# A change to a kernel

A Trainium2 kernel in Tile. Each change is traced through the code before it is run; then its result is given, and at the end why.

## The inputs

From the reference program:

~~~python
kernel_name = 'mk_seq_postln_d1_jaxref_r4_3487b8'
~~~

The reference program's inputs, by name, type and shape:

~~~text
L0_attn_x: float32 [8, 512, 256]
L0_attn_c_attn_w: float32 [768, 256]
L0_attn_c_attn_b: float32 [768]
L0_attn_q2l_w: float32 [32, 16]
L0_attn_q2l_b: float32 [32]
L0_attn_kv2l_w: float32 [32, 16]
L0_attn_kv2l_b: float32 [32]
L0_attn_l2o_w: float32 [16, 32]
L0_attn_l2o_b: float32 [16]
L0_attn_wqk_w: float32 [32, 32]
L0_attn_wqk_b: float32 [32]
L0_attn_cproj_w: float32 [256, 256]
L0_attn_cproj_b: float32 [256]
L0_ffn_norm_g: float32 [256]
L0_ffn_norm_b: float32 [256]
L0_ffn_slot_g: float32 [256]
L0_ffn_slot_b: float32 [256]
L0_ffn_scale: float32 [1]
L0_ffn_slot_embeds: float32 [16, 64, 256]
L0_ffn_Wg: float32 [16, 256, 512]
L0_ffn_bg: float32 [16, 512]
L0_ffn_Wu: float32 [16, 256, 512]
L0_ffn_bu: float32 [16, 512]
L0_ffn_Wd: float32 [16, 512, 256]
L0_ffn_bd: float32 [16, 256]
~~~

## The kernel

This version passes the check below.

~~~python
from contextlib import ExitStack, contextmanager
import numpy as np
import concourse.bass as bass
import concourse.tile as tile
from concourse import mybir
from concourse.masks import make_identity
from concourse._compat import with_exitstack
F32 = mybir.dt.float32
F32R = mybir.dt.float32r
BF16 = mybir.dt.bfloat16
AF = mybir.ActivationFunctionType
ALU = mybir.AluOpType
AX = mybir.AxisListType
PSUM = bass.MemoryType.PSUM
DRAM = bass.MemoryType.DRAM
P = 128
T = 512
C = 256
H = 16
HD = 16
L = 32
E = 16
S = 64
F = 512
NS = E * S
NB = T // P
EPS = 1e-5
SCALE = L ** -0.5
NEG = -1.0e30
OFF = (0, 512, 1024, 896)
VW = HD + 1
class Bufs:
    def __init__(self, pool, **bufs):
        self.pool, self.bufs = pool, bufs
    def tile(self, shape, dt=F32, tag=None, name=None):
        return self.pool.tile(shape, dt, tag=tag, name=name or tag, bufs=self.bufs.get(tag, 1))
def merge(streams):
    live = []
    for span, steps in streams:
        steps = list(steps)
        if steps:
            live.append([span[0], (span[1] - span[0]) / len(steps), steps])
    while live:
        s = min(live, key=lambda v: v[0])
        s[2].pop(0)()
        s[0] += s[1]
        if not s[2]:
            live.remove(s)
@with_exitstack
def tile_block(ctx: ExitStack, tc: tile.TileContext, a, out):
    nc = tc.nc
    x_in = a["x"]
    B = x_in.shape[0]
    psum = {}
    @contextmanager
    def psum_banks(**bufs):
        with tc.tile_pool(name="pp", bufs=1, space=PSUM) as pp:
            psum["pool"] = Bufs(pp, **bufs)
            yield
    def ps1(shape, name, tag="m"):
        return psum["pool"].tile(shape, F32, tag=tag, name=name)
    @contextmanager
    def sbuf(name, side=None, **bufs):
        with tc.tile_pool(name=name, bufs=1, side=side) as p:
            yield Bufs(p, **bufs)
    def enter(cm):
        return ctx.enter_context(cm)
    def split(hi, lo, src, lo_eng=None):
        nc.scalar.copy(hi, src)
        (lo_eng or nc.vector).tensor_tensor(lo, src, hi.bitcast(F32), ALU.subtract)
    def mm3(ps, a_hl, b_hl, first, last):
        (ah, al), (bh, bl) = a_hl, b_hl
        nc.tensor.matmul(ps, ah, bh, start=first, stop=False)
        nc.tensor.matmul(ps, ah, bl, start=False, stop=False)
        nc.tensor.matmul(ps, al, bh, start=False, stop=last)
    dp = Bufs(enter(tc.tile_pool(name="dp", bufs=1, space=DRAM)), qk_d=4)
    cp = enter(sbuf("cp"))
    ident = cp.tile([P, P], F32, "ident")
    make_identity(nc, ident)
    neghalf = cp.tile([P, 8], F32, "neghalf")
    nc.gpsimd.memset(neghalf, -0.5)
    bg_c = cp.tile([P, E * 4], F32, "bg_c")
    bu_c = cp.tile([P, E * 4], F32, "bu_c")
    def layernorm_stats(pool, src, n, tag):
        mv = pool.tile([P, n, 2], F32, tag + "mv")
        for i in range(n):
            st = pool.tile([P, 6], F32, tag + "st")
            nc.vector.bn_stats(st, src[:, i, :])
            nc.vector.bn_aggr(mv[:, i, :], st)
        rs = pool.tile([P, n], F32, tag + "rs")
        nc.gpsimd.tensor_scalar(rs, mv[:, :, 1], EPS, None, ALU.add)
        nc.gpsimd.tensor_tensor(rs, rs, neghalf[:, :n], ALU.pow)
        return mv, rs
    def normalise(dst, src, n, mv, rs):
        for i in range(n):
            nc.vector.tensor_scalar(
                dst[:, i, :], src[:, i, :], mv[:, i, 0:1], rs[:, i : i + 1], ALU.subtract, ALU.mult
            )
    x1_d = [dp.tile([P, NB, C], F32, f"x1_{b}") for b in range(B)]
    ec_d = [dp.tile([P, 8, T], F32, f"ec_{b}") for b in range(B)]
    se_pool = tc.tile_pool(name="sp", bufs=1, side="right")
    sep = Bufs(se_pool.__enter__())
    se = [sep.tile([P, 2, NS], F32R, f"se{i}") for i in range(2)]
    g_b = sep.tile([P, C], F32, "g_b")
    b_b = sep.tile([P, C], F32, "b_b")
    att = ExitStack()
    ac = att.enter_context(sbuf("ac"))
    att.enter_context(psum_banks(m=3, s1=2, s2=2, pv=1))
    identb = ac.tile([P, P], BF16, "identb")
    make_identity(nc, identb)
    maskb = ac.tile([P, P], BF16, "maskb")
    nc.gpsimd.memset(maskb, 0.0)
    nc.gpsimd.affine_select(
        out=maskb, in_=maskb, pattern=[[-1, P]], compare_op=ALU.is_ge, fill=NEG, base=0, channel_multiplier=1
    )
    cosT = ac.tile([P, T], F32, "cosT")
    sinT = ac.tile([P, T], F32, "sinT")
    wq = [ac.tile([P, 2, 2 * C], F32R, f"wq{i}") for i in range(2)]
    wk = [ac.tile([P, 2, 2 * C], F32R, f"wk{i}") for i in range(2)]
    wv = [ac.tile([P, 2, C], F32R, f"wv{i}") for i in range(2)]
    wo = [ac.tile([P, 2, C], F32R, f"wo{i}") for i in range(2)]
    qb_c = ac.tile([P, 4], F32, "qb_c")
    kb_c = ac.tile([P, 4], F32, "kb_c")
    wqkb_c = ac.tile([P, 1], F32, "wqkb_c")
    M1 = ac.tile([P, P], F32, "M1")
    M2 = ac.tile([P, P], F32, "M2")
    JT = ac.tile([P, P], F32, "JT")
    bo_b = ac.tile([P, C], F32, "bo_b")
    with sbuf("setup") as sp:
        def small(src, shape, name):
            t = sp.tile(shape, F32, name)
            nc.sync.dma_start(t, src)
            return t
        cw = small(a["c_attn_w"].rearrange("(n p) c -> p n c", p=P), [P, 6, C], "cw")
        q2l = small(a["q2l_w"], [L, HD], "q2l")
        kv2l = small(a["kv2l_w"], [L, HD], "kv2l")
        l2o = small(a["l2o_w"], [HD, L], "l2o")
        bm16 = small(a["bm16"], [P, 8], "bm16")
        bm32 = small(a["bm32"], [P, 4], "bm32")
        wqk = small(a["wqk_w"], [L, L], "wqk")
        Jm = small(a["j"], [P, P], "Jm")
        nc.sync.dma_start(JT, a["jt"])
        nc.sync.dma_start(cosT, a["cos"])
        nc.sync.dma_start(sinT, a["sin"])
        cproj = small(a["cproj_w"].rearrange("(n p) c -> p n c", p=P), [P, 2, C], "cproj")
        cpb = small(a["cproj_b"].partition_broadcast(P), [P, C], "cpb")
        cb = sp.tile([P, 6], F32, "cb")
        nc.scalar.dma_start(cb, a["c_attn_b"].rearrange("(n p) -> p n", p=P), allow_slow_non_contiguous=True)
        def column(src, n, name, t=None):
            if t is None:
                t = sp.tile([P, 1], F32, name)
            for i in range(P // n):
                nc.scalar.dma_start(t[i * n : (i + 1) * n, :], src.rearrange("(p o) -> p o", o=1))
            return t
        q2lb_c = column(a["q2l_b"], L, "q2lb_c")
        kv2lb_c = column(a["kv2l_b"], L, "kv2lb_c")
        column(a["wqk_b"], L, "wqkb", wqkb_c)
        kvb = sp.tile([L, 1], F32, "kvb")
        nc.scalar.dma_start(kvb, a["kv2l_b"].rearrange("(p o) -> p o", o=1))
        l2ob = sp.tile([HD, 1], F32, "l2ob")
        nc.scalar.dma_start(l2ob, a["l2o_b"].rearrange("(p o) -> p o", o=1))
        def tiled(src, k, rep, n, name):
            t = sp.tile([k, rep, n], F32, name)
            nc.vector.tensor_copy(t, src.unsqueeze(1).to_broadcast([k, rep, n]))
            return t.rearrange("k r n -> k (r n)")
        def blockdiag(lhs, rhs, n, mask, dst):
            nh = mask.shape[1]
            pt = ps1([P, n], "bd_p")
            nc.tensor.matmul(pt, lhs, rhs, start=True, stop=True)
            rep = sp.tile([P, n], F32, f"{dst.tensor.name}_r")
            nc.vector.tensor_copy(rep, pt)
            nc.vector.tensor_tensor(
                dst.rearrange("p (h n) -> p h n", n=n),
                rep.unsqueeze(1).to_broadcast([P, nh, n]),
                mask.unsqueeze(2).to_broadcast([P, nh, n]),
                ALU.mult,
            )
            return dst
        i32 = ident[:L, :L]
        BDq = blockdiag(tiled(q2l, L, 8, HD, "q2l_t"), i32, L, bm16, sp.tile([P, C], F32, "BDq"))
        kv_t = tiled(kv2l, L, 8, HD, "kv_t")
        BDk = blockdiag(kv_t, i32, L, bm16, sp.tile([P, C], F32, "BDk"))
        for dst, BD, base, bcol, lb in ((wq, BDq, 0, qb_c, q2lb_c), (wk, BDk, 2, kb_c, kv2lb_c)):
            for cc in range(2):
                pt = ps1([P, 2 * C], "wp")
                for hf in range(2):
                    nc.tensor.matmul(
                        pt[:, hf * C : (hf + 1) * C],
                        cw[:, base + hf, cc * P : (cc + 1) * P],
                        BD,
                        start=True,
                        stop=True,
                    )
                split(dst[0][:, cc, :], dst[1][:, cc, :], pt)
            pt = ps1([P, 4], "wbp")
            for j in range(4):
                nc.tensor.matmul(
                    pt[:, j : j + 1],
                    BD[:, (j % 2) * P : (j % 2 + 1) * P],
                    cb[:, base + j // 2 : base + j // 2 + 1],
                    start=True,
                    stop=True,
                )
            nc.vector.tensor_scalar(bcol, pt, lb, None, ALU.add)
        pt = ps1([L, HD], "l2op")
        nc.tensor.transpose(pt, l2o, ident[:HD, :HD])
        l2oT = sp.tile([L, HD], F32, "l2oT")
        nc.vector.tensor_copy(l2oT, pt)
        BDg = blockdiag(kv_t, l2oT, HD, bm16, sp.tile([P, P], F32, "BDg"))
        for cc in range(2):
            pt = ps1([P, C], "wvp")
            for hf in range(2):
                nc.tensor.matmul(
                    pt[:, hf * P : (hf + 1) * P], cw[:, 4 + hf, cc * P : (cc + 1) * P], BDg, start=True, stop=True
                )
            split(wv[0][:, cc, :], wv[1][:, cc, :], pt)
        blockdiag(tiled(wqk, L, 4, L, "wqk_t"), i32, L, bm32, M1)
        pt = ps1([P, P], "m2p")
        nc.tensor.matmul(pt, Jm, M1, start=True, stop=True)
        nc.vector.tensor_copy(M2, pt)
        l2oT8 = tiled(l2oT, L, 8, HD, "l2oT8")
        i16 = tiled(ident[:HD, :HD], HD, 8, HD, "i16")
        pt = ps1([P, 2], "cvp")
        for hf in range(2):
            col = pt[:, hf : hf + 1]
            nc.tensor.matmul(col, BDg, cb[:, 4 + hf : 5 + hf], start=True, stop=False)
            nc.tensor.matmul(col, l2oT8, kvb, start=False, stop=False)
            nc.tensor.matmul(col, i16, l2ob, start=False, stop=True)
        cv = sp.tile([P, 2], F32, "cv")
        nc.vector.tensor_copy(cv, pt)
        woT = sp.tile([P, 2, C], F32, "woT")
        for cc in range(2):
            pt = ps1([P, C], "cpp")
            for n in range(2):
                nc.tensor.transpose(pt[:, n * P : (n + 1) * P], cproj[:, n, cc * P : (cc + 1) * P], ident)
            nc.vector.tensor_copy(woT[:, cc, :], pt)
            split(wo[0][:, cc, :], wo[1][:, cc, :], woT[:, cc, :])
        pt = ps1([P, C], "bop")
        for cc in range(2):
            nc.tensor.matmul(
                pt, cv[:, cc : cc + 1].to_broadcast([P, P]), woT[:, cc, :], start=(cc == 0), stop=(cc == 1)
            )
        nc.vector.tensor_tensor(bo_b, pt, cpb, ALU.add)
    ap = att.enter_context(
        sbuf("ap", xt=2, xT0=2, xT1=2, V=2, y=2, rc=2, rs=2, qkhl=3, Q3=3, mx=2, nm=2, nr=2, pr=3, rz=2, lnmv=2, lnst=2,
             lnrs=2)
    )
    k3s = []
    for i in range(3):
        k3 = ap.tile([98, 4, T], F32R, f"K3_{i}")
        nc.gpsimd.memset(k3[96:98].bitcast(F32), 1.0)
        k3s.append(k3)
    seq = {}
    stacks = {}
    def load(b):
        xt = ap.tile([P, NB, C], F32, "xt")
        nc.sync.dma_start(xt, x_in[b].rearrange("(n p) c -> p n c", p=P))
        seq[b] = {"xt": xt}
    def transposed(src, hl, cc):
        pt = ps1([P, T], "xtp")
        for n in range(NB):
            nc.tensor.transpose(pt[:, n * P : (n + 1) * P], src[:, n, cc * P : (cc + 1) * P], ident)
        split(hl[0][:, cc, :], hl[1][:, cc, :], pt)
    def prologue(b):
        s = seq[b]
        xt = s["xt"]
        s["xT"] = xT = [ap.tile([P, 2, T], F32R, f"xT{i}") for i in range(2)]
        yield lambda: transposed(xt, xT, 0)
        yield lambda: transposed(xt, xT, 1)
        s["V"] = V = ap.tile([P, NB, H, VW], F32, "V")
        s["y"] = ap.tile([P, NB, C], F32, "y")
        def values(n2):
            if n2 == 0:
                nc.gpsimd.tensor_tensor(xt, xt, bo_b.unsqueeze(1).to_broadcast([P, NB, C]), ALU.add)
                nc.gpsimd.memset(V[:, :, :, HD : HD + 1], 1.0)
            pt = ps1([P, 2, C], "vp")
            for i in range(2):
                n = n2 * 2 + i
                blk = slice(n * P, (n + 1) * P)
                for cc in range(2):
                    mm3(pt[:, i, :], [t[:, cc, blk] for t in xT], [t[:, cc, :] for t in wv], cc == 0, cc == 1)
            nc.scalar.copy(V[:, n2 * 2 : n2 * 2 + 2, :, :HD], pt.rearrange("p n (h d) -> p n h d", d=HD))
        yield lambda: values(0)
        yield lambda: values(1)
    def project(g):
        b, j = divmod(g, 4)
        xT = seq[b]["xT"]
        Q3 = ap.tile([98, 4, T], F32R, "Q3")
        K3 = k3s[g % len(k3s)]
        stacks[g] = Q3, K3
        for w, bcol in ((wq, qb_c), (wk, kb_c)):
            st = {}
            def latent(cc, w=w, bcol=bcol, st=st):
                if cc == 0:
                    st["pt"] = ps1([P, T], "qkp")
                pt = st["pt"]
                mm3(pt, [t[:, cc, j * P : (j + 1) * P] for t in w], [t[:, cc, :] for t in xT], cc == 0, cc == 1)
                if cc == 1:
                    st["c"] = ap.tile([P, T], F32, "rc")
                    st["s"] = ap.tile([P, T], F32, "rs")
                    nc.vector.scalar_tensor_tensor(st["s"], pt, bcol[:, j : j + 1], sinT, ALU.add, ALU.mult)
                    nc.vector.scalar_tensor_tensor(st["c"], pt, bcol[:, j : j + 1], cosT, ALU.add, ALU.mult)
            def rotate(w=w, st=st):
                pr = ps1([P, T], "ropep")
                o = ap.tile([P, 2, T], F32R, "qkhl")
                if w is wq:
                    nc.tensor.matmul(pr, M2, st["s"], start=True, stop=False)
                    nc.tensor.matmul(pr, M1, st["c"], start=False, stop=True)
                    nc.scalar.activation(o[:, 0, :], pr, AF.Identity, bias=wqkb_c)
                    nc.vector.scalar_tensor_tensor(
                        o[:, 1, :], pr, wqkb_c, o[:, 0, :].bitcast(F32), ALU.add, ALU.subtract
                    )
                else:
                    nc.tensor.matmul(pr, JT, st["s"], start=True, stop=True)
                    nc.vector.tensor_tensor(st["c"], pr, st["c"], ALU.add)
                    nc.scalar.copy(o[:, 0, :], st["c"])
                    nc.gpsimd.tensor_tensor(o[:, 1, :], st["c"], o[:, 0, :].bitcast(F32), ALU.subtract)
                d = dp.tile([2, L, 4, T], F32, "qk_d")
                for i in range(2):
                    nc.sync.dma_start(d[i].rearrange("l h t -> h l t"), o[:, i, :].bitcast(F32))
                both = d.rearrange("i l h t -> (i l) h t")
                if w is wq:
                    nc.sync.dma_start(Q3[0:64].bitcast(F32), both)
                    nc.sync.dma_start(Q3[64:96].bitcast(F32), d[0])
                else:
                    nc.sync.dma_start(K3[0:32].bitcast(F32), d[0])
                    nc.sync.dma_start(K3[32:96].bitcast(F32), both)
            yield lambda f=latent: f(0)
            yield lambda f=latent: f(1)
            yield rotate
    def pass1(g):
        Q3, K3 = stacks[g]
        mx = ap.tile([P, 4, NB], F32, "mx")
        def block(qb, h0, nh):
            n = (qb + 1) * P
            pt = ps1([P, nh, n], "s1", tag="s1")
            for i in range(nh):
                nc.tensor.matmul(
                    pt[:, i, :], Q3[0:96, h0 + i, qb * P : (qb + 1) * P], K3[0:96, h0 + i, :n], start=True, stop=False
                )
                nc.tensor.matmul(pt[:, i, qb * P :], identb, maskb, start=False, stop=True)
            nc.vector.tensor_reduce(mx[:, h0 : h0 + nh, qb], pt, AX.X, ALU.max)
        for qb in range(NB):
            nh = (4, 2, 1, 1)[qb]
            for h0 in range(0, 4, nh):
                yield lambda v=(qb, h0, nh): block(*v)
        def finish():
            nm = ap.tile([P, 2, 4, NB], F32R, "nm")
            nc.vector.tensor_scalar(nm[:, 0], mx, -1.0, None, ALU.mult)
            nc.vector.scalar_tensor_tensor(nm[:, 1], mx, -1.0, nm[:, 0].bitcast(F32), ALU.mult, ALU.subtract)
            pt = ps1([32, P], "nmp")
            nc.tensor.transpose(pt, nm.rearrange("p i h q -> p (i h q)").bitcast(F32), ident)
            nr = ap.tile([32, P], F32R, "nr")
            nc.vector.tensor_copy(nr, pt)
            for i in range(2):
                nc.sync.dma_start(
                    Q3[96 + i : 97 + i].rearrange("o h (q t) -> o (h q) t", t=P).bitcast(F32),
                    nr[i * 16 : (i + 1) * 16, :].bitcast(F32),
                )
        yield finish
    probs = {}
    def pass2(g, hp):
        Q3, K3 = stacks[g]
        pr = probs[g, hp] = ap.tile([P, 2, 1280], F32, "pr")
        st = {}
        def block(i, k):
            h = hp * 2 + i
            if k == 0:
                if i == 0:
                    st["pm"] = ps1([P, 2, C], "s2m", tag="s2")
                parts, dst = ((2, st["pm"][:, i, :]),), pr[:, :, 1024:]
                pt = st["pm"] if i == 1 else None
            elif k == 1:
                pt = ps1([P, T], "s2a", tag="s2")
                parts, dst = ((0, pt),), pr[:, i, :512]
            else:
                pt = ps1([P, T], "s2b", tag="s2")
                parts, dst = ((1, pt[:, :384]), (3, pt[:, 384:])), pr[:, i, 512:1024]
            for kb, o in parts:
                nc.tensor.matmul(o, K3[:, h, kb * P : (kb + 1) * P], Q3[:, h, kb * P :], start=True, stop=True)
            if pt is not None:
                nc.scalar.activation(dst, pt, AF.Exp, scale=SCALE)
        for i, k in ((0, 0), (1, 0), (0, 1), (0, 2), (1, 1), (1, 2)):
            yield lambda v=(i, k): block(*v)
        def causal():
            for kb in (2, 0, 1, 3):
                blk = pr[:, :, OFF[kb] : OFF[kb] + P]
                nc.gpsimd.affine_select(
                    out=blk,
                    in_=blk,
                    pattern=[[0, 2], [1, P]],
                    compare_op=ALU.is_ge,
                    fill=0.0,
                    base=0,
                    channel_multiplier=-1,
                )
        yield causal
    def pv(g, hp):
        b, j = divmod(g, 4)
        V, y = seq[b]["V"], seq[b]["y"]
        pr = probs.pop((g, hp))
        st = {}
        def block(qb, i):
            if "po" not in st:
                st["po"] = ps1([P, NB, 2, VW], "pv", tag="pv")
            po = st["po"]
            for kb in range(qb + 1):
                o = OFF[kb] + (qb - kb) * P
                nc.tensor.matmul(
                    po[:, qb, i, :],
                    pr[:, i, o : o + P],
                    V[:, kb, j * 4 + hp * 2 + i, :],
                    start=(kb == 0),
                    stop=(kb == qb),
                )
            if (qb, i) == (NB - 1, 1):
                rz = ap.tile([P, NB, 2], F32, "rz")
                nc.vector.reciprocal(rz, po[:, :, :, HD])
                c0 = (j * 4 + hp * 2) * HD
                nc.vector.tensor_tensor(
                    y[:, :, c0 : c0 + 2 * HD].rearrange("p q (h d) -> p q h d", d=HD),
                    po[:, :, :, :HD],
                    rz.unsqueeze(3).to_broadcast([P, NB, 2, HD]),
                    ALU.mult,
                )
        for qb in range(NB):
            for i in range(2):
                yield lambda v=(qb, i): block(*v)
    def epilogue(b):
        s = seq.pop(b)
        y, xb = s["y"], s["xt"]
        yT = [ap.tile([P, 2, T], F32R, f"yT{i}") for i in range(2)]
        yield lambda: transposed(y, yT, 0)
        yield lambda: transposed(y, yT, 1)
        def outproj(n2):
            pt = ps1([P, 2, C], "op")
            for i in range(2):
                blk = slice((n2 * 2 + i) * P, (n2 * 2 + i + 1) * P)
                for cc in range(2):
                    mm3(pt[:, i, :], [t[:, cc, blk] for t in yT], [t[:, cc, :] for t in wo], cc == 0, cc == 1)
            nc.vector.tensor_tensor(xb[:, n2 * 2 : n2 * 2 + 2, :], pt, xb[:, n2 * 2 : n2 * 2 + 2, :], ALU.add)
        yield lambda: outproj(0)
        yield lambda: outproj(1)
        def norm():
            mv, rs = layernorm_stats(ap, xb, NB, "ln")
            x1 = ap.tile([P, NB, C], F32, "x1")
            normalise(x1, xb, NB, mv, rs)
            nc.sync.dma_start(x1_d[b], x1)
        yield norm
    def slot_prep():
        sg = ap.tile([P, C], F32, "sg")
        sb = ap.tile([P, C], F32, "sb")
        sc_c = ap.tile([P, 1], F32, "sc_c")
        def first():
            nc.sync.dma_start(sg, a["slot_g"].partition_broadcast(P))
            nc.sync.dma_start(sb, a["slot_b"].partition_broadcast(P))
            nc.sync.dma_start(sc_c, a["scale"].partition_broadcast(P))
            nc.sync.dma_start(g_b, a["norm_g"].partition_broadcast(P))
            nc.sync.dma_start(b_b, a["norm_b"].partition_broadcast(P))
            for dst, name in ((bg_c, "bg"), (bu_c, "bu")):
                t = ap.tile([E * 4, P], F32, name + "_s")
                nc.sync.dma_start(t, a[name].rearrange("e (n f) -> (e n) f", f=P))
                pt = ps1([P, E * 4], name + "_p")
                nc.tensor.transpose(pt, t, ident[: E * 4, : E * 4])
                nc.vector.tensor_copy(dst, pt)
        yield first
        def pair(k):
            sr = ap.tile([P, 2, C], F32, "sr")
            rows = a["slot_embeds"].rearrange("e s d -> (e s) d").rearrange("(n p) d -> p n d", p=P)
            nc.sync.dma_start(sr, rows[:, 2 * k : 2 * k + 2, :])
            mv, rs = layernorm_stats(ap, sr, 2, "se")
            normalise(sr, sr, 2, mv, rs)
            nc.gpsimd.tensor_tensor(sr, sr, sg.unsqueeze(1).to_broadcast([P, 2, C]), ALU.mult)
            nc.gpsimd.tensor_tensor(sr, sr, sb.unsqueeze(1).to_broadcast([P, 2, C]), ALU.add)
            nc.vector.tensor_scalar(sr, sr, sc_c, None, ALU.mult)
            pt = ps1([P, 2, 2 * P], "sep")
            for dc in range(2):
                for i in range(2):
                    nc.tensor.transpose(
                        pt[:, dc, i * P : (i + 1) * P], sr[:, i, dc * P : (dc + 1) * P], ident
                    )
            sl = slice(k * 2 * P, (k + 1) * 2 * P)
            split(se[0][:, :, sl], se[1][:, :, sl], pt)
        for k in range(4):
            yield lambda k=k: pair(k)
    def steps(*gens):
        for g in gens:
            yield from g
    load(0)
    merge([((0, 1), prologue(0))])
    G = 4 * B
    for g in range(G + 3):
        b, j = divmod(g, 4)
        if j == 0 and b + 1 < B:
            load(b + 1)
        streams = []
        if 0 <= g - 2 < G:
            streams.append(((0.0, 1.0), steps(pass2(g - 2, 0), pass2(g - 2, 1))))
        if g < G:
            streams.append(((0.0, 0.5), project(g)))
        if j == 2 and b + 1 < B:
            streams.append(((0.5, 1.0), prologue(b + 1)))
        if 0 <= g - 1 < G:
            streams.append(((0.1, 0.75), pass1(g - 1)))
        late = [pv(g - 3, 1)] if 0 <= g - 3 < G else []
        if late and (g - 3) % 4 == 3:
            late.append(epilogue((g - 3) // 4))
        if late:
            streams.append(((0.0, 0.5), steps(*late)))
        if 0 <= g - 2 < G:
            streams.append(((0.6, 1.0), pv(g - 2, 0)))
        if g == 3:
            streams.append(((0.0, 1.0), slot_prep()))
        merge(streams)
    att.close()
    qp = enter(sbuf("qp", q=5))
    wstack = ExitStack()
    wp = wstack.enter_context(sbuf("wp", w=4))
    slots = [None] * 4
    def expert_weights(e):
        ws = []
        for name, n in (("Wg", 2), ("Wu", 2), ("Wd", 4)):
            t = wp.tile([P, n, 2 * F // n], F32, "w")
            nc.sync.dma_start(t, a[name][e].rearrange("(n p) f -> p n f", p=P))
            ws.append(t)
        return ws
    with psum_banks(m=3, lp=3, ed=2), sbuf(
        "rp", x1=1, xh0=2, xh1=2, xnT0=2, xnT1=2, lt=2, rm=2, nms=2, sums=2, ed0=2, ed1=2, ex=2, rz1=2, mn=2, lnmv=2,
        lnst=2, lnrs=2,
    ) as rp:
        def prepare(b):
            r = {}
            def norm():
                x1 = rp.tile([P, NB, C], F32, "x1")
                nc.sync.dma_start(x1, x1_d[b])
                mv, rs = layernorm_stats(rp, x1, NB, "ln")
                normalise(x1, x1, NB, mv, rs)
                nc.gpsimd.tensor_tensor(x1, x1, g_b.unsqueeze(1).to_broadcast([P, NB, C]), ALU.mult)
                nc.gpsimd.tensor_tensor(x1, x1, b_b.unsqueeze(1).to_broadcast([P, NB, C]), ALU.add)
                r["xh"] = [rp.tile([P, NB, C], F32R, f"xh{i}") for i in range(2)]
                split(r["xh"][0], r["xh"][1], x1, nc.gpsimd)
                r["xn"] = x1
                r["xT"] = [rp.tile([P, 2, T], F32R, f"xnT{i}") for i in range(2)]
            def turn(cc):
                pt = ps1([P, T], "xntp")
                for n in range(NB):
                    nc.tensor.transpose(
                        pt[:, n * P : (n + 1) * P], r["xn"][:, n, cc * P : (cc + 1) * P], ident
                    )
                split(r["xT"][0][:, cc, :], r["xT"][1][:, cc, :], pt)
            return r, [norm, lambda: turn(0), lambda: turn(1)]
        def route(b, r):
            lt = rp.tile([P, 8, T], F32, "lt")
            rm = rp.tile([P, T], F32, "rm")
            nms = rp.tile([P, 8], F32, "nms")
            sums = rp.tile([P, 8], F32, "sums")
            eds, exs = {}, {}
            def logits(sc):
                pt = ps1([P, T], "lp", tag="lp")
                for cc in range(2):
                    mm3(
                        pt,
                        [t[:, cc, sc * P : (sc + 1) * P] for t in se],
                        [t[:, cc, :] for t in r["xT"]],
                        cc == 0,
                        cc == 1,
                    )
                nc.vector.tensor_reduce(nms[:, sc : sc + 1], pt, AX.X, ALU.max, negate=True)
                nc.scalar.copy(lt[:, sc, :], pt)
                if sc == 0:
                    nc.vector.tensor_copy(rm, pt)
                else:
                    nc.vector.tensor_tensor(rm, pt, rm, ALU.max)
                ex = exs[sc] = rp.tile([P, T], F32, "ex")
                nc.scalar.activation(
                    ex, lt[:, sc, :], AF.Exp, bias=nms[:, sc : sc + 1], accum_out=sums[:, sc : sc + 1]
                )
                rz = rp.tile([P, 1], F32, "rz1")
                nc.vector.reciprocal(rz, sums[:, sc : sc + 1])
                nc.gpsimd.tensor_scalar(ex, ex, rz, None, ALU.mult)
            def turn(sc):
                if sc % 2 == 0:
                    eds[sc // 2] = [rp.tile([P, NB, 2 * P], F32R, f"ed{i}") for i in range(2)]
                ed, ex = eds[sc // 2], exs.pop(sc)
                pt = ps1([P, NB, P], "edp", tag="ed")
                for n in range(NB):
                    nc.tensor.transpose(pt[:, n, :], ex[:, n * P : (n + 1) * P], ident)
                sl = slice((sc % 2) * P, (sc % 2 + 1) * P)
                split(ed[0][:, :, sl], ed[1][:, :, sl], pt)
            def gather(q):
                ed = eds.pop(q)
                pt = ps1([P, 2, 2 * P], "slp")
                for dc in range(2):
                    for n in range(NB):
                        mm3(
                            pt[:, dc, :],
                            [t[:, n, dc * P : (dc + 1) * P] for t in r["xh"]],
                            [t[:, n, :] for t in ed],
                            n == 0,
                            n == NB - 1,
                        )
                if slots[q] is None:
                    slots[q] = qp.tile([P, 2, 4, B, S], F32, "q")
                nc.scalar.copy(slots[q][:, :, :, b, :], pt.rearrange("p c (e s) -> p c e s", s=S))
            def combine():
                pt = ps1([P, NB, P], "rmp")
                for n in range(NB):
                    nc.tensor.transpose(pt[:, n, :], rm[:, n * P : (n + 1) * P], ident)
                mn = rp.tile([P, NB], F32, "mn")
                nc.vector.tensor_reduce(mn, pt, AX.X, ALU.max)
                pt = ps1([P, T], "bcp")
                for n in range(NB):
                    nc.tensor.matmul(
                        pt[:, n * P : (n + 1) * P],
                        mn[:, n : n + 1].to_broadcast([P, P]),
                        ident,
                        start=True,
                        stop=True,
                    )
                nc.scalar.copy(rm, pt)
            def weights(h):
                sl = slice(h * 4, (h + 1) * 4)
                for sc in range(h * 4, h * 4 + 4):
                    (nc.gpsimd if sc % 2 else nc.vector).tensor_tensor(lt[:, sc, :], lt[:, sc, :], rm, ALU.subtract)
                nc.scalar.activation(lt[:, sl, :], lt[:, sl, :], AF.Exp)
                nc.sync.dma_start(ec_d[b][:, sl, :], lt[:, sl, :])
            main = []
            for sc in range(8 + 3):
                if sc < 8:
                    main.append(lambda sc=sc: logits(sc))
                if 0 <= sc - 2 < 8:
                    main.append(lambda sc=sc: turn(sc - 2))
                if sc >= 4 and sc % 2 == 0:
                    main.append(lambda sc=sc: gather((sc - 4) // 2))
            return main, [combine, lambda: weights(0), lambda: weights(1)]
        r, first = prepare(0)
        merge([((0, 1), first)])
        rest = []
        for b in range(B):
            main, after = route(b, r)
            streams = [((0, 1), main), ((0, 0.4), rest)]
            if b + 1 < B:
                r, nxt = prepare(b + 1)
                streams.append(((0.3, 1.0), nxt))
            merge(streams)
            rest = after
        merge([((0, 1), rest)])
        ahead = {0: expert_weights(0)}
    se_pool.__exit__(None, None, None)
    NT = B * S
    eo = [None] * 4
    ecs = {}
    def prefetch(b):
        ecs[b] = qp.tile([P, 8, T], F32, "q")
        nc.sync.dma_start(ecs[b], ec_d[b])
    with psum_banks(m=8), sbuf("ep", wh=5, wl=5, sh=2, sl=2, hh=6, hl=6, g=3, bd=2) as ep:
        def halves(e, w):
            d = {}
            for i, t in enumerate(w):
                h, l = (ep.tile(list(t.shape), F32R, k) for k in ("wh", "wl"))
                split(h, l, t, nc.gpsimd)
                d[i] = [h, l]
            q = slots[e // 4]
            s = [ep.tile([P, 2, NT], F32R, k) for k in ("sh", "sl")]
            src = q[:, :, e % 4].rearrange("p c b s -> p c (b s)")
            split(s[0], s[1], src, nc.gpsimd)
            bd = ep.tile([P, C], F32, "bd")
            nc.sync.dma_start(bd, a["bd"][e].partition_broadcast(P))
            return d, s, bd
        for e in range(E):
            if e + 1 < E:
                ahead[e + 1] = expert_weights(e + 1)
            d, s, bd = halves(e, ahead.pop(e))
            h = []
            for f in range(4):
                pts = []
                for w in (d[0], d[1]):
                    pt = ps1([P, NT], "gup")
                    for cc in range(2):
                        mm3(
                            pt,
                            [t[:, cc, f * P : (f + 1) * P] for t in w],
                            [t[:, cc, :] for t in s],
                            cc == 0,
                            cc == 1,
                        )
                    pts.append(pt)
                g = ep.tile([P, NT], F32, "g")
                k = e * 4 + f
                nc.scalar.activation(g, pts[0], AF.Gelu, bias=bg_c[:, k : k + 1])
                nc.vector.scalar_tensor_tensor(g, pts[1], bu_c[:, k : k + 1], g, ALU.add, ALU.mult)
                h.append([ep.tile([P, NT], F32R, k2) for k2 in ("hh", "hl")])
                split(h[f][0], h[f][1], g)
            if e % 4 == 0:
                eo[e // 4] = qp.tile([P, 2, B, C], F32, "q")
            dst = eo[e // 4][:, (e % 4) // 2]
            for tb in range(NT // P):
                pt = ps1([P, C], "eop")
                for f in range(4):
                    mm3(
                        pt,
                        [t[:, tb * P : (tb + 1) * P] for t in h[f]],
                        [t[:, f, :] for t in d[2]],
                        f == 0,
                        f == 3,
                    )
                o = (e % 2) * S
                for i in range(2):
                    nc.vector.tensor_tensor(
                        dst[o : o + S, 2 * tb + i, :], pt[i * S : (i + 1) * S, :], bd[i * S : (i + 1) * S, :], ALU.add
                    )
        prefetch(0)
    wstack.close()
    with psum_banks(m=8), sbuf("fp", x1=2, es0=2, es1=2, z=2, rz=2, o=2, lnmv=2, lnst=2, lnrs=2) as fp:
        oss = []
        for i in range(2):
            t = [fp.tile([P, 8, C + 2], F32R, f"os{i}{k}") for k in range(2)]
            nc.gpsimd.memset(t[0][:, :, C:].bitcast(F32), 1.0)
            nc.gpsimd.memset(t[1][:, :, C:].bitcast(F32), 0.0)
            oss.append(t)
        for b in range(B):
            x1 = fp.tile([P, NB, C], F32, "x1")
            nc.sync.dma_start(x1, x1_d[b])
            ec = ecs.pop(b)
            es = [fp.tile([P, 8, T], F32R, f"es{i}") for i in range(2)]
            os_ = oss[b % 2]
            for q in range(4):
                sl = slice(2 * q, 2 * q + 2)
                split(es[0][:, sl, :], es[1][:, sl, :], ec[:, sl, :])
                split(os_[0][:, sl, :C], os_[1][:, sl, :C], eo[q][:, :, b, :], nc.gpsimd)
            if b + 1 < B:
                prefetch(b + 1)
            z = fp.tile([P, NB, C], F32, "z")
            for n in range(NB):
                pt = ps1([P, C + 2], "fop")
                blk = slice(n * P, (n + 1) * P)
                for sc in range(8):
                    mm3(pt, [t[:, sc, blk] for t in es], [t[:, sc, :] for t in os_], sc == 0, sc == 7)
                rz = fp.tile([P, 1], F32, "rz")
                nc.vector.reciprocal(rz, pt[:, C : C + 1])
                nc.vector.scalar_tensor_tensor(z[:, n, :], pt[:, :C], rz, x1[:, n, :], ALU.mult, ALU.add)
            mv, rs = layernorm_stats(fp, z, NB, "ln")
            o = fp.tile([P, NB, C], F32, "o")
            normalise(o, z, NB, mv, rs)
            nc.sync.dma_start(out[b].rearrange("(n p) c -> p n c", p=P), o)
_ATTN = ["x", "c_attn_w", "c_attn_b", "q2l_w", "q2l_b", "kv2l_w", "kv2l_b", "l2o_w", "l2o_b", "wqk_w", "wqk_b",
         "cproj_w", "cproj_b"]
_FFN = ["norm_g", "norm_b", "slot_g", "slot_b", "scale", "slot_embeds", "Wg", "bg", "Wu", "bu", "Wd", "bd"]
def _shape_constants():
    inv = np.float32(1.0) / np.power(np.float32(10000.0), np.arange(0, L, 2, dtype=np.float32) / np.float32(L))
    fr = np.outer(np.arange(T, dtype=np.float32), inv.astype(np.float32)).astype(np.float32)
    cos = np.tile(np.repeat(np.cos(fr), 2, axis=1).T, (4, 1)).astype(np.float32)
    sin = np.tile(np.repeat(np.sin(fr), 2, axis=1).T, (4, 1)).astype(np.float32)
    j = np.zeros((P, P), np.float32)
    for i in range(0, P, 2):
        j[i, i + 1] = -1.0
        j[i + 1, i] = 1.0
    r = np.arange(P)
    bm16 = (r[:, None] // 16 == np.arange(8)[None]).astype(np.float32)
    bm32 = (r[:, None] // 32 == np.arange(4)[None]).astype(np.float32)
    return {"cos": cos, "sin": sin, "j": j, "jt": np.ascontiguousarray(j.T), "bm16": bm16, "bm32": bm32}
def kernel(**inputs):
    import concourse.bacc as bacc
    from concourse.bass_utils import run_bass_kernel_spmd
    nc = bacc.Bacc("TRN2", target_bir_lowering=False, num_devices=1)
    arrays, aps = {}, {}
    src = {n: inputs[f"L0_attn_{n}"] for n in _ATTN}
    src.update({n: inputs[f"L0_ffn_{n}"] for n in _FFN})
    src.update(_shape_constants())
    for n, v in src.items():
        v = np.ascontiguousarray(v)
        arrays[f"in_{n}_dram"] = v
        aps[n] = nc.dram_tensor(f"in_{n}_dram", v.shape, mybir.dt.from_np(v.dtype), kind="ExternalInput").ap()
    o = nc.dram_tensor("out_0_dram", aps["x"].shape, F32, kind="ExternalOutput").ap()
    with tile.TileContext(nc) as tc:
        tile_block(tc, aps, o)
    r = run_bass_kernel_spmd(nc, [arrays], core_ids=[0])
    return r.results[0]["out_0_dram"]
~~~

## The check

Each version is built for the chip and then run in the instruction-level simulator with its race detector on. The run must end, and the outputs must be finite and agree with the reference within bounds. A version can fail by a data race, a semaphore race, a deadlock, NaN or inf, wrong values, a read of memory that it has not written, or a refusal by the build. The simulator fills memory that was never written with NaN and refuses most reads of bytes that still belong to an earlier tile. Tile gives a tile its slot at its first write; tiles of one tag take their slots in the order in which the code first writes them, while other ready work may be reordered; a deadlock over slots is found when the kernel is built. The race detector takes semaphore waits and drains, with what follows from them, as order. Queue order serves between TensorE's matmuls and transposes, except in the row-tile case below; on another engine it does not order a compute instruction's write after an earlier compute instruction's read, whatever the distance. It also counts as data races, when nothing orders them, two engines on one PSUM bank and 32-partition quadrant, reads included; two matmuls from different row tiles of one tiling mode into one bank and quadrant; and two Pool instructions in which different Q7 cores both read or both write the same 16 partitions, the cores being counted from each operand's start partition. A wait on an engine's compute instruction covers its earlier compute instructions. Most reads of SBUF or PSUM bytes last written under another tensor's name are refused, padding included.

## Change 1, to the kernel above

~~~diff
--- before.py
+++ after.py
@@ -1,3 +1,4 @@
+import math
 from contextlib import ExitStack, contextmanager
 import numpy as np
 import concourse.bass as bass
@@ -8,6 +9,7 @@
 F32 = mybir.dt.float32
 F32R = mybir.dt.float32r
 BF16 = mybir.dt.bfloat16
+FP16 = mybir.dt.float16
 AF = mybir.ActivationFunctionType
 ALU = mybir.AluOpType
 AX = mybir.AxisListType
@@ -28,7 +30,12 @@
 SCALE = L ** -0.5
 NEG = -1.0e30
 OFF = (0, 512, 1024, 896)
-VW = HD + 1
+VW = 3 * HD + 1
+SHIFT = 12 * math.log(2.0) / SCALE
+LAG = 2
+LO_ON_DVE = (True, False, False, False)
+ATT_BANKS = {"m": 3, "s1": 2, "s2": 2, "pv": 1}
+SPAN = {"project": (0.0, 0.5), "pass1": (0.1, 0.75)}
 class Bufs:
     def __init__(self, pool, **bufs):
         self.pool, self.bufs = pool, bufs
@@ -105,7 +112,7 @@
     b_b = sep.tile([P, C], F32, "b_b")
     att = ExitStack()
     ac = att.enter_context(sbuf("ac"))
-    att.enter_context(psum_banks(m=3, s1=2, s2=2, pv=1))
+    att.enter_context(psum_banks(**ATT_BANKS))
     identb = ac.tile([P, P], BF16, "identb")
     make_identity(nc, identb)
     maskb = ac.tile([P, P], BF16, "maskb")
@@ -242,7 +249,7 @@
             )
         nc.vector.tensor_tensor(bo_b, pt, cpb, ALU.add)
     ap = att.enter_context(
-        sbuf("ap", xt=2, xT0=2, xT1=2, V=2, y=2, rc=2, rs=2, qkhl=3, Q3=3, mx=2, nm=2, nr=2, pr=3, rz=2, lnmv=2, lnst=2,
+        sbuf("ap", xt=2, xT0=2, xT1=2, V=2, y=2, rc=2, rs=2, qkhl=3, Q3=3, mx=2, nm=2, nr=2, pr=2, ph=4, pl=4, rz=2, ys=2, lnmv=2, lnst=2,
              lnrs=2)
     )
     k3s = []
@@ -267,19 +274,25 @@
         s["xT"] = xT = [ap.tile([P, 2, T], F32R, f"xT{i}") for i in range(2)]
         yield lambda: transposed(xt, xT, 0)
         yield lambda: transposed(xt, xT, 1)
-        s["V"] = V = ap.tile([P, NB, H, VW], F32, "V")
+        s["V"] = V = ap.tile([P, NB, H, VW], BF16, "V")
         s["y"] = ap.tile([P, NB, C], F32, "y")
         def values(n2):
             if n2 == 0:
                 nc.gpsimd.tensor_tensor(xt, xt, bo_b.unsqueeze(1).to_broadcast([P, NB, C]), ALU.add)
-                nc.gpsimd.memset(V[:, :, :, HD : HD + 1], 1.0)
+                nc.gpsimd.memset(V[:, :, :, VW - 1 :], 1.0)
             pt = ps1([P, 2, C], "vp")
             for i in range(2):
                 n = n2 * 2 + i
                 blk = slice(n * P, (n + 1) * P)
                 for cc in range(2):
                     mm3(pt[:, i, :], [t[:, cc, blk] for t in xT], [t[:, cc, :] for t in wv], cc == 0, cc == 1)
-            nc.scalar.copy(V[:, n2 * 2 : n2 * 2 + 2, :, :HD], pt.rearrange("p n (h d) -> p n h d", d=HD))
+            v1, v2, v3 = (V[:, n2 * 2 : n2 * 2 + 2, :, i * HD : (i + 1) * HD] for i in range(3))
+            pt = pt.rearrange("p n (h d) -> p n h d", d=HD)
+            res = ap.tile([P, 2, H, HD], F32, "vr")
+            nc.scalar.copy(v1, pt)
+            nc.vector.tensor_tensor(res, pt, v1, ALU.subtract)
+            nc.scalar.copy(v2, res)
+            nc.gpsimd.tensor_tensor(v3, res, v2, ALU.subtract)
         yield lambda: values(0)
         yield lambda: values(1)
     def project(g):
@@ -346,8 +359,9 @@
                 yield lambda v=(qb, h0, nh): block(*v)
         def finish():
             nm = ap.tile([P, 2, 4, NB], F32R, "nm")
-            nc.vector.tensor_scalar(nm[:, 0], mx, -1.0, None, ALU.mult)
-            nc.vector.scalar_tensor_tensor(nm[:, 1], mx, -1.0, nm[:, 0].bitcast(F32), ALU.mult, ALU.subtract)
+            nc.vector.tensor_scalar(mx, mx, -1.0, SHIFT, ALU.mult, ALU.add)
+            nc.vector.tensor_copy(nm[:, 0], mx)
+            nc.vector.tensor_tensor(nm[:, 1], mx, nm[:, 0].bitcast(F32), ALU.subtract)
             pt = ps1([32, P], "nmp")
             nc.tensor.transpose(pt, nm.rearrange("p i h q -> p (i h q)").bitcast(F32), ident)
             nr = ap.tile([32, P], F32R, "nr")
@@ -359,32 +373,22 @@
                 )
         yield finish
     probs = {}
-    def pass2(g, hp):
+    outs = {}
+    def pass2(g, h):
         Q3, K3 = stacks[g]
-        pr = probs[g, hp] = ap.tile([P, 2, 1280], F32, "pr")
-        st = {}
-        def block(i, k):
-            h = hp * 2 + i
-            if k == 0:
-                if i == 0:
-                    st["pm"] = ps1([P, 2, C], "s2m", tag="s2")
-                parts, dst = ((2, st["pm"][:, i, :]),), pr[:, :, 1024:]
-                pt = st["pm"] if i == 1 else None
-            elif k == 1:
-                pt = ps1([P, T], "s2a", tag="s2")
-                parts, dst = ((0, pt),), pr[:, i, :512]
-            else:
-                pt = ps1([P, T], "s2b", tag="s2")
-                parts, dst = ((1, pt[:, :384]), (3, pt[:, 384:])), pr[:, i, 512:1024]
-            for kb, o in parts:
+        pr = ap.tile([P, 1280], F32, "pr")
+        ph = ap.tile([P, 1280], FP16, "ph")
+        pl = ap.tile([P, 1280], FP16, "pl")
+        probs[g, h] = ph, pl
+        def block(k):
+            n = (512, 512, 256)[k]
+            pt = ps1([P, n], "s2", tag="s2")
+            for kb, o in (((0, pt),), ((1, pt[:, :384]), (3, pt[:, 384:])) if k == 1 else (), ((2, pt),))[k]:
                 nc.tensor.matmul(o, K3[:, h, kb * P : (kb + 1) * P], Q3[:, h, kb * P :], start=True, stop=True)
-            if pt is not None:
-                nc.scalar.activation(dst, pt, AF.Exp, scale=SCALE)
-        for i, k in ((0, 0), (1, 0), (0, 1), (0, 2), (1, 1), (1, 2)):
-            yield lambda v=(i, k): block(*v)
-        def causal():
-            for kb in (2, 0, 1, 3):
-                blk = pr[:, :, OFF[kb] : OFF[kb] + P]
+            nc.scalar.activation(pr[:, k * 512 : k * 512 + n], pt, AF.Exp, scale=SCALE)
+        def finish():
+            for blk in (pr[:, : 2 * T].rearrange("p (a b) -> p a b", a=2)[:, :, :P],
+                        pr[:, OFF[3] : OFF[3] + 2 * P].rearrange("p (a b) -> p a b", a=2)):
                 nc.gpsimd.affine_select(
                     out=blk,
                     in_=blk,
@@ -394,38 +398,47 @@
                     base=0,
                     channel_multiplier=-1,
                 )
-        yield causal
-    def pv(g, hp):
+            nc.scalar.copy(ph, pr)
+            (nc.vector if LO_ON_DVE[h] else nc.gpsimd).tensor_tensor(pl, pr, ph, ALU.subtract)
+        yield lambda: block(0)
+        yield lambda: block(1)
+        yield lambda: (block(2), finish())
+    def pv(g, h):
         b, j = divmod(g, 4)
         V, y = seq[b]["V"], seq[b]["y"]
-        pr = probs.pop((g, hp))
-        st = {}
-        def block(qb, i):
-            if "po" not in st:
-                st["po"] = ps1([P, NB, 2, VW], "pv", tag="pv")
-            po = st["po"]
+        parts = probs.pop((g, h))
+        i = h % 2
+        def block(qb):
+            if i == 0 and qb == 0:
+                outs[g, h // 2] = ps1([P, NB, 2, VW], "pv", tag="pv")
+            po = outs[g, h // 2]
             for kb in range(qb + 1):
                 o = OFF[kb] + (qb - kb) * P
-                nc.tensor.matmul(
-                    po[:, qb, i, :],
-                    pr[:, i, o : o + P],
-                    V[:, kb, j * 4 + hp * 2 + i, :],
-                    start=(kb == 0),
-                    stop=(kb == qb),
+                for t in parts:
+                    nc.tensor.matmul(
+                        po[:, qb, i, :],
+                        t[:, o : o + P],
+                        V[:, kb, j * 4 + h, :],
+                        start=(kb == 0 and t is parts[0]),
+                        stop=(kb == qb and t is parts[1]),
+                    )
+            if i == 1 and qb == NB - 1:
+                del outs[g, h // 2]
+                rz = ap.tile([P, NB, 2], F32, "rz")
+                ys = ap.tile([P, NB, 2, HD], F32, "ys")
+                nc.vector.reciprocal(rz, po[:, :, :, VW - 1])
+                nc.vector.tensor_reduce(
+                    ys, po[:, :, :, : 3 * HD].rearrange("p q h (i d) -> p q h d i", d=HD), AX.X, ALU.add
                 )
-            if (qb, i) == (NB - 1, 1):
-                rz = ap.tile([P, NB, 2], F32, "rz")
-                nc.vector.reciprocal(rz, po[:, :, :, HD])
-                c0 = (j * 4 + hp * 2) * HD
+                c0 = (j * 4 + h - 1) * HD
                 nc.vector.tensor_tensor(
                     y[:, :, c0 : c0 + 2 * HD].rearrange("p q (h d) -> p q h d", d=HD),
-                    po[:, :, :, :HD],
+                    ys,
                     rz.unsqueeze(3).to_broadcast([P, NB, 2, HD]),
                     ALU.mult,
                 )
         for qb in range(NB):
-            for i in range(2):
-                yield lambda v=(qb, i): block(*v)
+            yield lambda qb=qb: block(qb)
     def epilogue(b):
         s = seq.pop(b)
         y, xb = s["y"], s["xt"]
@@ -443,9 +456,8 @@
         yield lambda: outproj(1)
         def norm():
             mv, rs = layernorm_stats(ap, xb, NB, "ln")
-            x1 = ap.tile([P, NB, C], F32, "x1")
-            normalise(x1, xb, NB, mv, rs)
-            nc.sync.dma_start(x1_d[b], x1)
+            normalise(xb, xb, NB, mv, rs)
+            nc.sync.dma_start(x1_d[b], xb)
         yield norm
     def slot_prep():
         sg = ap.tile([P, C], F32, "sg")
@@ -458,14 +470,14 @@
             nc.sync.dma_start(g_b, a["norm_g"].partition_broadcast(P))
             nc.sync.dma_start(b_b, a["norm_b"].partition_broadcast(P))
             for dst, name in ((bg_c, "bg"), (bu_c, "bu")):
-                t = ap.tile([E * 4, P], F32, name + "_s")
+                t = ap.tile([E * 4, P], F32, "bs")
                 nc.sync.dma_start(t, a[name].rearrange("e (n f) -> (e n) f", f=P))
                 pt = ps1([P, E * 4], name + "_p")
                 nc.tensor.transpose(pt, t, ident[: E * 4, : E * 4])
                 nc.vector.tensor_copy(dst, pt)
         yield first
         def pair(k):
-            sr = ap.tile([P, 2, C], F32, "sr")
+            sr = ap.tile([P, 2, C], F32, "vr")
             rows = a["slot_embeds"].rearrange("e s d -> (e s) d").rearrange("(n p) d -> p n d", p=P)
             nc.sync.dma_start(sr, rows[:, 2 * k : 2 * k + 2, :])
             mv, rs = layernorm_stats(ap, sr, 2, "se")
@@ -495,20 +507,19 @@
             load(b + 1)
         streams = []
         if 0 <= g - 2 < G:
-            streams.append(((0.0, 1.0), steps(pass2(g - 2, 0), pass2(g - 2, 1))))
+            streams.append(((0.0, 1.0), steps(*(pass2(g - 2, h) for h in range(4)))))
         if g < G:
-            streams.append(((0.0, 0.5), project(g)))
+            streams.append((SPAN["project"], project(g)))
         if j == 2 and b + 1 < B:
             streams.append(((0.5, 1.0), prologue(b + 1)))
         if 0 <= g - 1 < G:
-            streams.append(((0.1, 0.75), pass1(g - 1)))
-        late = [pv(g - 3, 1)] if 0 <= g - 3 < G else []
-        if late and (g - 3) % 4 == 3:
-            late.append(epilogue((g - 3) // 4))
-        if late:
-            streams.append(((0.0, 0.5), steps(*late)))
+            streams.append((SPAN["pass1"], pass1(g - 1)))
+        if 0 <= g - 3 < G:
+            streams.append(((0.0, 0.5), steps(*(pv(g - 3, h) for h in range(4 - LAG, 4)))))
+            if (g - 3) % 4 == 3:
+                streams.append(((0.5, 1.0), epilogue((g - 3) // 4)))
         if 0 <= g - 2 < G:
-            streams.append(((0.6, 1.0), pv(g - 2, 0)))
+            streams.append(((0.5, 1.0), steps(*(pv(g - 2, h) for h in range(4 - LAG)))))
         if g == 3:
             streams.append(((0.0, 1.0), slot_prep()))
         merge(streams)
~~~

### Trace

1. The diff, hunk by hunk.
 - Header: FP16, `VW = 49`, `SHIFT`, `LAG = 2`, and tables for banks and spans with unchanged values.
 - `ap` pool: `pr` 3→2, new `ph=4`, `pl=4`, `ys=2`, default-one `vr`; `xt=2` stays.
 - `prologue`: V becomes BF16 in three parts, with residual `vr` and the ones column at index 48.
 - `pass1.finish`: `mx` is negated and shifted in place, then split into `nm`.
 - `pass2`: one head per generator, fp32 `pr`, and an FP16 pair `ph`, `pl`.
 - `pv`: one head per generator; `po` is [P,4,2,49] in tag `pv`; new `ys` reduction.
 - `norm`: normalises `xb` in place; `x1` is gone.
 - `slot_prep`: tags `bs` and `vr` are shared.
 - Driver: `pv` heads 2 and 3 lag one iteration; `epilogue` moves to its own stream at (0.5, 1.0).

2. Space. V grows from 2×4352 to 2×6272 bytes, +3840. `pr` was 3×10240 = 30720; now 2×5120 + 4×2560 + 4×2560 = 30720. `ys` adds 1024. `vr` (2048) replaces `sr` (2048). `x1` removes 4096, and one of the two bias tiles removes 512. The net change is about +256 bytes, taking V and `ys` against `x1` and `bs`: 3840+1024−4096−512 = 256. The attention banks remain 3+2+2+1 = 8. `po` has 392 fp32 = 1568 bytes, inside one bank.

3. Values. Does the shift overflow FP16? `SCALE*SHIFT = 12 ln 2`, so an allowed score has exponential at most about 4096, below the FP16 limit. Unmasked future entries in the diagonal block could be larger, but `affine_select` sets them to 0.0 in fp32 `pr` before `nc.scalar.copy(ph, pr)`. The denominator column carries the same factor, so `rz` cancels it. This closes.

4. Mask and layout. Block k=0 fills `pr[0:512]` with kb 0; k=1 fills 512:896 with kb 1 and 896:1024 with kb 3; k=2 fills 1024:1280 with kb 2. The first select view takes offsets 0 and 512, the second 896 and 1024: all four diagonal blocks. Every byte of `pr` is written before `ph` and `pl` read it.

5. V. `v1`, `v2`, `v3` cover columns 0:48 and the memset covers `VW - 1 :` = 48. The VectorE subtraction has one PSUM input; the Pool subtraction reads only SBUF. Nothing in V is read unwritten.

6. PSUM groups. Could a `start` clear an open group? In `block(qb)`, kb and `t` run to the end before the next group starts; start is at kb 0 with `parts[0]`, stop at kb = qb with `parts[1]`. The Trainium skill's PSUM page says `first_mm` clears the written bits of the bank but not the data, so finished columns survive. Heads 0 and 1 share one `po`, heads 2 and 3 the next. `tensor_reduce` views q and h with steps 98 and 49, which combine into one dimension of 8. This closes. FP16 stationary with BF16 moving data is not stated as forbidden; the Trainium skill does not say.

7. Do the `ph` slots cycle? For head 0 at iteration g, `finish` comes at 2/12; its old slot was read by `pv` at 0.5 to 1.0 of iteration g−1. For head 2, `finish` comes at 8/12, after the late `pv` at 0 to 0.5. Both orders put the release first. `merge` lists the generators eagerly, but `pass2` is listed before `pv(g-2, …)`, so `probs.pop` finds its keys.

8. The epilogue move. Which `xt` slots are live? `xt` has 2. `load(b + 1)` runs at j=0. For b=1 this is g=4: `xt(2)` needs a slot while `xt(0)` and `xt(1)` hold both. `xt(0)` is last used by `epilogue(0)`, emitted where `(g - 3) % 4 == 3`, which is g=6. So the load of `xt(2)` must be held until `epilogue(0)` ends; other ready work may pass it.

9. What needs `xt(2)`? `prologue(2)` is emitted at `j == 2`, also g=6, with span (0.5, 1.0): four steps at 0.5, 0.625, 0.75, 0.875. Its first step is `transposed(xt, xT, 0)`, whose `pt = ps1([P, T], "xtp")` is in the default tag `m`. The first write of that tile is a transpose that reads `xt(2)`.

10. Where was the epilogue before? It followed 8 `pv` steps in one stream of 13 over (0.0, 0.5), so its five steps fell at about 0.31 to 0.46, before any `prologue(2)` step. All its `m` tiles preceded `xtp`, `xt(0)` was freed, and the load could go.

11. Now `epilogue(0)` has five steps at 0.5, 0.6, 0.7, 0.8, 0.9. At the 0.5 tie `min` takes the earlier list entry, and the prologue is appended before the epilogue. Of these two streams' tiles, the code order in tag `m` is therefore `xtp(xt2, cc=0)`, `xtp(y0, cc=0)`, `xtp(y0, cc=1)`, `xtp(xt2, cc=1)`, the first `op` tile, and so on. Even if rounding flipped the tie, the 0.625 and 0.75 prologue steps precede the second outproj at 0.8.

12. Does the cycle close? `xtp(xt2)` waits for the load of `xt(2)`; the load waits for the slot of `xt(0)`; that slot is released only after `outproj` and `norm` of `epilogue(0)`; `outproj(1)` needs an `m` tile that comes later in code order than `xtp(xt2)`. Tiles of one tag are first written in code order, so it cannot overtake. Having three `m` slots does not help, because the wait is on order, not on count.

13. Does this occur for the real B? It needs b−1 ≥ 0 and b+1 < B, that is B ≥ 3. `setup_inputs` is not printed. Tag `q` holds `[P, 2, 4, B, S]`, `[P, 8, T]` and `[P, 2, B, C]`: with B=8 all are 16 KiB, and `[P, NT]` is 512 fp32, one full bank. The inputs list gives `L0_attn_x` as [8, 512, 256], so B=8; B=2 would escape.

14. The remaining places. In-place `normalise(xb, xb, …)` works on identical per-element ranges, and the store of `xb` only lengthens its life. `vr` is freed between `prologue(1)`, `slot_prep` and `prologue(2)`. `mx` in place is followed by tracked reads. None of these closes a cycle.

15. Weighing: the numerics, space and PSUM groups hold. The one fault is the slot cycle at g=6 between `xt(2)`, `xt(0)` and tag `m`, certain on every schedule if B is at least 3. The forecast is a deadlock found at the build.

Verdict before the run: it deadlocks (chance of passing: 10 in 100).

### Result

The version deadlocked.

~~~text
DeadlockException: Deadlock detected!
Tile xt_1168 (needed by I-1169, InstDMACopy from kernel.py::264) is waiting for a slot of tag 'xt' (without tag= or offset=, a tile's tag is its name) of pool 'ap' (bufs=2); all of that tag's slots are held by xt_289, xt_347.
Tile V_2928 (needed by I-3196, InstMemset from kernel.py::282) is waiting for a slot of tag 'V' (without tag= or offset=, a tile's tag is its name) of pool 'ap' (bufs=2); all of that tag's slots are held by V_1725, V_519.
If the tiles on a line above must be live at the same time, raise bufs= for their tag or give some of them another tag.
  line 786, in kernel: with tile.TileContext(nc) as tc:
~~~

## Trying a fix

Steps 8 to 12 found it: xt_1168 is the batch-2 load at g=4, held off by xt_289 and xt_347. V_2928, waiting behind V_1725 and V_519, is a later consequence. The repair is to emit epilogue(0) before prologue(2); a third xt slot would cost 4096 bytes.

~~~diff
--- before.py
+++ after.py
@@ -516,7 +516,8 @@
             streams.append((SPAN["pass1"], pass1(g - 1)))
         if 0 <= g - 3 < G:
-            streams.append(((0.0, 0.5), steps(*(pv(g - 3, h) for h in range(4 - LAG, 4)))))
+            late = [pv(g - 3, h) for h in range(4 - LAG, 4)]
             if (g - 3) % 4 == 3:
-                streams.append(((0.5, 1.0), epilogue((g - 3) // 4)))
+                late.append(epilogue((g - 3) // 4))
+            streams.append(((0.0, 0.5), steps(*late)))
         if 0 <= g - 2 < G:
             streams.append(((0.5, 1.0), steps(*(pv(g - 2, h) for h in range(4 - LAG)))))
~~~

Eight pv steps and five epilogue steps again share 0.0 to 0.5, so the last epilogue step falls near 0.46, before the first prologue step at 0.5. The xt slot can then be freed without a later m tile. No tile is added. Attention-phase SBUF counts to about 212608 bytes of about 212,800, a thin margin. Mixed FP16 and BF16 matmuls, and races not reached before, remain the open risks. Chance of passing: 85 in 100.

The patched version passed the check.

The passing run confirms that putting `epilogue` back behind the late `pv` heads breaks the cycle, and that the mixed FP16 and BF16 matmuls and the tight SBUF total pass the check; it was not run on a chip. The patch cures the fault for the check. It gives up only the separate (0.5, 1.0) span of the epilogue. A third `xt` slot would break the cycle too, but exceeds the roughly 200 bytes that the forecast's count leaves.

## Why change 1 failed

The rule comes from the check's text: tiles of one tag are first written in the order in which the code writes them. A tile whose first write waits for a slot, here through the `xt` tile that it reads, must therefore not stand in a shared tag ahead of tiles that must be written before that slot is freed.

In the first kernel all five epilogue steps fell before 0.5, and that protected the same `load` and `prologue` lines.

On a chip. The build stops while the instructions are being ordered, so no program exists and nothing reaches a chip.

The trace in hindsight. Steps 8 to 12 decided it and hold: the `xt` hold from g=4, the tie at 0.5, and the code order in tag `m`. The recounts agree: prologue steps at 0.5, 0.625, 0.75, 0.875; the old epilogue at 8/26 to 12/26, about 0.31 to 0.46; a space change of 256 bytes; 392 fp32 in `po`.

Step 13 needed B, and `setup_inputs` is not printed. The deadlock needs B of at least 3, and the inputs list, with `L0_attn_x` of [8, 512, 256], gives B = 8. Step 6 left the FP16 by BF16 matmul open. The patched version keeps those lines and passes, so the check accepts them.

To carry over. When a stream that frees a tile is moved to a later span, list the first writes in each shared tag by their `merge` times. Check that no tile whose first write waits for the freed slot, directly or through what it reads, comes ahead of a tile of the same tag that must be written before that slot is freed.
